# A change to a kernel

A Trainium2 kernel in raw Bass. Each change is traced through the code before it is run; then its result is given, and at the end why.

## The inputs

From the reference program:

~~~python
kernel_name = 'mk_prb_d1_jaxref_r8_4bef2e'
_drawn_inputs = setup_inputs
def setup_inputs(seed: int=0):
    np.random.seed(seed)
    _w = jnp.asarray
    def _L0_attn_setup():
        import jax, jax.numpy as jnp
        import numpy as np
        N_HEAD = 16
        HEAD_SIZE = 128
        EMBED = 128
        MULTI_HEAD_SIZE = HEAD_SIZE // N_HEAD
        B, S = (4, 256)
        key = jax.random.key(seed)
        k1, k2, k3, k4 = jax.random.split(key, 4)
        x = jax.random.normal(k1, (B, S, EMBED), dtype=jnp.float32)
        w_qkv = jax.random.normal(k2, (3 * HEAD_SIZE, EMBED), dtype=jnp.float32) * 0.02
        w_proj = jax.random.normal(k3, (EMBED, HEAD_SIZE), dtype=jnp.float32) * 0.02
        b_proj = jax.random.normal(k4, (EMBED,), dtype=jnp.float32) * 0.02
        return {'x': x, 'w_qkv': w_qkv, 'w_proj': w_proj, 'b_proj': b_proj}
    _L0_attn_in = _L0_attn_setup()
    def _L0_ffn_setup():
        import jax, jax.numpy as jnp
        import numpy as np
        D_IN, D_H, D_OUT = (128, 128, 128)
        D_MOE = 512
        N_EXPERTS = 8
        TOP_K = 2
        key = jax.random.key(seed)
        ks = jax.random.split(key, 10)
        s = lambda d: 1.0 / np.sqrt(d)
        x = jax.random.normal(ks[0], (2, 256, D_IN), dtype=jnp.float32)
        W_in = jax.random.normal(ks[1], (D_IN, D_H), dtype=jnp.float32) * s(D_IN)
        b_in = jnp.zeros((D_H,), jnp.float32)
        W_gate = jax.random.normal(ks[2], (D_H, N_EXPERTS), dtype=jnp.float32) * s(D_H)
        b_gate = jnp.zeros((N_EXPERTS,), jnp.float32)
        W1 = jax.random.normal(ks[3], (N_EXPERTS, D_H, D_MOE), dtype=jnp.float32) * s(D_H)
        b1 = jnp.zeros((N_EXPERTS, D_MOE), jnp.float32)
        W2 = jax.random.normal(ks[4], (N_EXPERTS, D_MOE, D_H), dtype=jnp.float32) * s(D_MOE)
        b2 = jnp.zeros((N_EXPERTS, D_H), jnp.float32)
        W_out = jax.random.normal(ks[5], (D_H, D_OUT), dtype=jnp.float32) * s(D_H)
        b_out = jnp.zeros((D_OUT,), jnp.float32)
        return {'x': x, 'W_in': W_in, 'b_in': b_in, 'W_gate': W_gate, 'b_gate': b_gate, 'W1': W1, 'b1': b1, 'W2': W2, 'b2': b2, 'W_out': W_out, 'b_out': b_out}
    _L0_ffn_in = _L0_ffn_setup()
    _d = {'L0_attn_x': _L0_attn_in['x'], 'L0_attn_w_qkv': _L0_attn_in['w_qkv'], 'L0_attn_w_proj': _L0_attn_in['w_proj'], 'L0_attn_b_proj': _L0_attn_in['b_proj'], 'L0_ffn_W_in': _L0_ffn_in['W_in'], 'L0_ffn_b_in': _L0_ffn_in['b_in'], 'L0_ffn_W_gate': _L0_ffn_in['W_gate'], 'L0_ffn_b_gate': _L0_ffn_in['b_gate'], 'L0_ffn_W1': _L0_ffn_in['W1'], 'L0_ffn_b1': _L0_ffn_in['b1'], 'L0_ffn_W2': _L0_ffn_in['W2'], 'L0_ffn_b2': _L0_ffn_in['b2'], 'L0_ffn_W_out': _L0_ffn_in['W_out'], 'L0_ffn_b_out': _L0_ffn_in['b_out']}
    _x0 = _d['L0_attn_x']
    _d['L0_attn_x'] = jax.random.normal(jax.random.fold_in(jax.random.key(seed), 1), (1, 2048, 128), dtype=_x0.dtype)
    del _x0
    return _d
def setup_inputs(seed=0):
    import zlib
    import numpy as np
    out = dict(_drawn_inputs(seed))
    spreads = {'L0_ffn_b_in': (0.0, 0.1),
     'L0_ffn_b_gate': (0.0, 0.1),
     'L0_ffn_b1': (0.0, 0.492),
     'L0_ffn_b2': (0.0, 0.356),
     'L0_ffn_b_out': (0.0, 0.1)}
    factors = {'L0_attn_w_qkv': 8.0, 'L0_attn_w_proj': 8.0, 'L0_attn_b_proj': 8.994}
    for name, (base, spread) in spreads.items():
        noise = np.random.default_rng([zlib.crc32(name.encode()), seed]).standard_normal(out[name].shape)
        drawn = base * np.exp(spread * noise) if base else spread * noise
        out[name] = jnp.asarray(drawn.astype(out[name].dtype))
    for name, factor in factors.items():
        out[name] = (out[name] * factor).astype(out[name].dtype)
    return out
~~~

## The kernel

This version passes the check below. Parts that the changes do not touch are left out, as marked.

~~~python
import concourse.bass as bass
from concourse import mybir
from contextlib import ExitStack
FP32 = mybir.dt.float32
FP32R = mybir.dt.float32r
I32 = mybir.dt.int32
U32 = mybir.dt.uint32
ALU = mybir.AluOpType
ACT = mybir.ActivationFunctionType
AX = mybir.AxisListType
def attention_moe_kernel(nc, x, w_qkv, w_proj, b_proj, w_in, b_in, w_gate, b_gate,
                         w1, b1, w2, b2, w_out, b_out, out):
    P = 128
    S, D = x.shape[1], x.shape[2]
    NT = S // P
    NE, _, DM = w1.shape
    HC = DM // P
    BK = 512
# ... lines 19 to 24 stand in the diff
    SCALE = 1.0 / float(D // HEADS) ** 0.5
    EPS = 1e-5
    LOWEST = -3.0e38
    ctx = ExitStack()
    with ctx:
        def sb(name, shape, dt=FP32):
            return ctx.enter_context(nc.sbuf_tensor(name, shape, dt))
        def sem(name):
            return ctx.enter_context(nc.semaphore(name))
# ... lines 34 to 36 left out
        xnT_hi = sb("xnT_hi", [P, S], FP32R)
        xnT_lo = sb("xnT_lo", [P, S], FP32R)
        v_hi = sb("v_hi", [P, NT, D], FP32R)
        v_lo = sb("v_lo", [P, NT, D], FP32R)
        q_hi = sb("q_hi", [P, BK], FP32R)
        q_lo = sb("q_lo", [P, BK], FP32R)
        probs = sb("probs", [P, S])
        pt_hi = sb("pt_hi", [P, 2, NT, 2 * P], FP32R)
# ... lines 45 to 50 left out
        mm_hi = sb("mm_hi", [P, D], FP32R)
        mm_lo = sb("mm_lo", [P, D], FP32R)
        vt_hi = sb("vt_hi", [P, 2, D], FP32R)
        vt_lo = sb("vt_lo", [P, 2, D], FP32R)
        gate_w = sb("gate_w", [P, 2, P], FP32R)
        wpT = sb("wpT", [P, D])
        wo_sb = sb("wo_sb", [P, D])
# ... lines 58 to 64 stand in the diff
        b1_col = sb("b1_col", [P, NE, HC])
        b2_sb = sb("b2_sb", [P, NE, D])
        stats = sb("stats", [P, NT, 6])
        mv = sb("mv", [P, NT, 2])
        veps = sb("veps", [P, NT])
        std = sb("std", [P, NT])
        rstd = sb("rstd", [P, NT])
        newton = sb("newton", [P, NT])
        nmr = sb("nmr", [P, NT])
# ... lines 74 to 82 left out
        both = sb("both", [P, NT, NE])
# ... lines 84 to 105 left out
        xgT_hi = sb("xgT_hi", [P, BK], FP32R)
        xgT_lo = sb("xgT_lo", [P, BK], FP32R)
# ... lines 108 to 114 left out
        t_rows = w2_sb[:, S:2 * S].rearrange("p (j d) -> p j d", d=D)
# ... lines 116 to 120 left out
        moeT = w2_sb[:, S:2 * S]
        midT = oT_all[:, NT // 2:NT, :].rearrange("p (b c) n -> p b c n", b=2)
        b1_rows = mid[0:NE * HC, 0, 0:P]
        def raw(ap):
            return ap.bitcast(FP32)
        ps_s = ctx.enter_context(nc.psum_tensor("ps_s", [P, NR, BK], FP32))
        ps_t = ctx.enter_context(nc.psum_tensor("ps_t", [P, 2, BK], FP32))
# ... lines 128 to 134 stand in the diff
            pT_done pt_hi_ready pt_lo_ready pv_done oT_copied
            route_link gap_ready e2_ready both_ready prefix_done slots_ready experts_ready scattered
            w1_split w2_loaded xn_act_ready ln_bias_ready w1_hi_ready
            xg_loaded xgT_done xgT_hi_ready xgT_lo_ready l1_done l1_copied midT_done midT_ready
            y_done y_ready combined moe_link moeT_done moeT_ready
# ... lines 140 to 145 left out
        def expert_of(eng, first, n):
            _, values = nc.values_load_multi_w_load_instructions(
                texp[0:1, bass.ds(first, n)], engines=[eng.engine], min_val=0, max_val=NE - 1,
                skip_runtime_bounds_check_because="a count of experts that is clamped to the last one")
            return list(values)
# ... lines 151 to 161 stand in the diff
            xv = x.rearrange("o (p j) e -> p (o j) e", p=P)
# ... lines 163 to 177 stand in the diff
            sp.dma_start(w2v[:, 0:NE // 2], w2_src[:, 0:NE // 2]).then_inc(Z["w2_loaded"], 16)
            xg_src = slots_in.rearrange("(t p) d -> p t d", p=P)
            y_dst = slots_out.rearrange("(t p) d -> p t d", p=P)
            def load_xg(b):
                sp.dma_start(xg[:, :, :], xg_src[:, bass.ds(b * TB, TB), :]).then_inc(Z["xg_loaded"], 16)
            def store_y(b, h):
                sp.wait_ge(Z["y_ready"], b * TB + (2 * h + 2))
                sp.dma_start(y_dst[:, bass.ds(b * TB + 2 * h, 2), :], y_sb[:, 2 * h:2 * h + 2, :]).then_inc(s_y[h], 16)
            sp.wait_ge(Z["scattered"], 16 * TOPK * NT)
            sp.wait_ge(Z["w1_split"], NE)
# ... lines 188 to 191 left out
            with sp.Fori(0, MB - 2) as b:
                store_y(b, 0)
                sp.wait_ge(Z["xgT_done"], b + 2)
# ... lines 195 to 200 left out
            for r in range(NR):
                sp.wait_ge(Z["out_added"], r + 1)
                sp.dma_start(ov[:, TB * r:TB * (r + 1), :], x_sb[:, TB * r:TB * (r + 1), :]).then_inc(Z["stored"], 16)
# ... lines 204 to 212 stand in the diff
                      allow_small_or_imprecise_dtypes=True).then_inc(Z["consts"], 1)
            pool.iota(thr[:, :], pattern=[[P, NT]], base=0, channel_multiplier=0,
# ... lines 215 to 227 stand in the diff
                pool.wait_ge(Z["w1_hi_ready"], e + 1)
                pool.tensor_tensor(w1_lo[:, e, :], w1_raw[:, e % 2, :], raw(w1_hi[:, e, :]),
                                   ALU.subtract).then_inc(Z["w1_split"], 1)
            pool.wait_ge(Z["zeroed"], 32)
            pool.wait_ge(Z["slots_ready"], 1)
            pool.wait_ge(Z["rows_ready"], NT // 2)
            for j in range(NT):
# ... lines 235 to 241 stand in the diff
            pool.wait_ge(Z["x_biased"], 1)
            pool.tensor_tensor(x_sb[:, :, :], x_sb[:, :, :], bsum[:, 0:1, :].to_broadcast([P, NT, D]),
                               ALU.add).then_inc(Z["x_biased"], 1)
            for h in range(2):
                pool.wait_ge(s_y[h], 16 * MB)
            pool.wait_ge(Z["y_done"], MT)
# ... lines 248 to 255 left out
        def _(act):
            act.preload_act_table(ACT.Sqrt)
            wv_ = w_qkv.rearrange("(t p) e -> p t e", p=P)
            act.dma_start(w_raw[:, 0:3, :], wv_).then_inc(Z["w_loaded"], 16)
            act.dma_start(w_raw[:, 3, :], w_proj).then_inc(Z["w_loaded"], 16)
            act.dma_start(w_raw[:, 4, :], w_in).then_inc(Z["w_loaded"], 16)
            act.dma_start(wo_sb[:, :], w_out).then_inc(Z["w_loaded"], 16)
            act.dma_start(wg_sb[:, :], w_gate).then_inc(Z["w_loaded"], 16)
            act.dma_start(bin_col[:, :], b_in.rearrange("(p a) -> p a", a=1)).then_inc(Z["w_loaded"], 16)
            act.dma_start(b1_rows, b1.rearrange("e (c p) -> (e c) p", p=P)).then_inc(Z["w_loaded"], 16)
            def rows(v, n):
# ... lines 267 to 279 stand in the diff
            act.activation(vt_hi[:, 1, :], w_raw[:, 4, :], ACT.Copy).then_inc(Z["w_hi_ready"], 1)
            act.activation(mm_hi[:, :], ps_m[:, 0:D], ACT.Copy).then_inc(Z["w_hi_ready"], 1)
            act.activation(b1_col[:, :, :].rearrange("p e c -> p (e c)"), ps_m[:, 3 * D:3 * D + NE * HC],
                           ACT.Copy).then_inc(Z["w_hi_ready"], 1)
            def normalise(r):
                if r >= 2:
                    act.wait_ge(Z["xT_done"], r - 1)
# ... lines 287 to 300 stand in the diff
            for r in range(NR):
# ... lines 302 to 323 stand in the diff
                    if tr:
                        if b == 0 and (c - 1) % 2 == 0 and not (exact(it) and i < 5):
                            act.wait_ge(Z["pv_done"], it * 2 + ((c - 1) // 2 - 1))
                        act.wait_ge(Z["pT_done"], (i - 1) * NR + (b + 1))
                        act.activation(pt_hi[:, (c - 1) // 2 % 2, TB * b:TB * (b + 1), P * ((c - 1) % 2):P * ((c - 1) % 2 + 1)],
                                       ps_t[:, b % 2, :].rearrange("k (c q) -> k c q", q=P),
                                       ACT.Copy).then_inc(Z["pt_hi_ready"], 1)
                    if scores:
                        if b == 0:
                            act.wait_ge(Z["neg_max_ready"], i + 1)
                        act.activation(probs[:, BK * b:BK * (b + 1)], ps_s[:, b, :], ACT.Exp,
                                       bias=neg_max[:, c % 2:c % 2 + 1],
                                       accum_out=sums[:, bass.ds(i * NR + b, 1)]).then_inc(Z["exp_done"], 1)
                    if between[b]:
                        between[b]()
            def copy_o(g):
# ... lines 340 to 353 stand in the diff
            step(0, 5)
            step(0, 6, between=(None, None, lambda: xgT_split(0), None))
            copy_o(1)
            def moe_relu(b, u, e):
# ... lines 358 to 361 left out
                for c in range(HC):
                    act.activation(midT[:, (u - 1) % 2, c, :], ps_t[:, (u - 1) % 2, P * c:P * (c + 1)], ACT.Relu,
                                   bias=b1_col[:, bass.ds(e, 1), c]).then_inc(Z["midT_ready"], 1)
# ... lines 365 to 376 left out
            def attention_group(it):
# ... lines 378 to 382 left out
                step(it, 6)
                copy_o(it * 2 + 1)
            with act.Fori(1, NR - 1) as it:
                attention_group(it)
            step(NR - 1, 3)
            step(NR - 1, 4, scores=False)
# ... lines 389 to 395 stand in the diff
            count = {"ln": 0, "route": 0, "sums": 0}
            def link(key, inst):
                count[key] += 1
# ... lines 399 to 429 stand in the diff
                for j in range(TB * r, TB * r + 2):
# ... lines 431 to 441 stand in the diff
            dve.tensor_tensor(mm_lo[:, :], ps_m[:, 0:D], raw(mm_hi[:, :]), ALU.subtract).then_inc(Z["w_lo_ready"], 1)
            for r in range(NR):
# ... lines 444 to 467 stand in the diff
                    for b in range(NR):
                        dve.wait_ge(Z["scores_done"], i * NR + (b + 1))
                        dve.tensor_reduce(bank_max[:, c % 2, b:b + 1], ps_s[:, b, :], AX.X, ALU.max).then_inc(Z["part_max"], 1)
                        if early[b]:
                            early[b]()
                    dve.wait_ge(Z["part_max"], (i + 1) * NR)
                    dve.tensor_reduce(neg_max[:, c % 2:c % 2 + 1], bank_max[:, c % 2, :], AX.X, ALU.max,
                                      negate=True).then_inc(Z["neg_max_ready"], 1)
                for b in range(NR):
                    if tr:
                        G = (c - 1) // 2 % 2
                        at = (slice(None), G, slice(TB * b, TB * (b + 1)), slice(P * ((c - 1) % 2), P * ((c - 1) % 2 + 1)))
                        dve.wait_ge(Z["pt_hi_ready"], (i - 1) * NR + (b + 1))
                        dve.tensor_tensor(pt_lo[at], ps_t[:, b % 2, :].rearrange("k (c q) -> k c q", q=P),
                                          raw(pt_hi[at]), ALU.subtract).then_inc(Z["pt_lo_ready"], 1)
                    if between[b]:
                        between[b]()
            def bc_e(t):
                return t[:, :].unsqueeze(2).to_broadcast([P, NT, NE])
            def route(make, *at, **how):
                if count["route"]:
                    dve.wait_ge(Z["route_link"], count["route"])
                make(*at, **how).then_inc(Z["route_link"], 1)
                count["route"] += 1
            desc_b = desc[:, :].unsqueeze(1).to_broadcast([P, NT, NE])
            every = (slice(None),) * 3
            def pick_first(one):
                route(dve.tensor_tensor, eq[every], eq[every], desc_b, ALU.mult)
                route(dve.tensor_reduce, pick[:, :], eq[every], AX.X, ALU.max)
# ... lines 497 to 503 stand in the diff
                route(dve.tensor_reduce, top1[:, :], lg[every], AX.X, ALU.max)
            def route_first():
                route(dve.tensor_tensor, eq[every], lg[every], bc_e(top1), ALU.is_equal)
                pick_first(one1)
            def route_second():
# ... lines 509 to 512 left out
                dve.tensor_tensor(gap[:, :], top2[:, :], top1[:, :], ALU.subtract).then_inc(Z["gap_ready"], 1)
            def route_both():
# ... lines 515 to 518 left out
            def route_counts():
# ... lines 520 to 525 left out
            def route_tiles():
# ... lines 527 to 531 left out
            def route_bases():
# ... lines 533 to 537 left out
            def route_slots():
# ... lines 539 to 546 left out
            def route_experts():
                route(dve.tensor_tensor, cmp[every], tile_no[:, :].unsqueeze(2).to_broadcast([P, MT, NE]),
                      tiles_c[:, :].unsqueeze(1).to_broadcast([P, MT, NE]), ALU.is_ge)
                route(dve.tensor_reduce, texp_f[:, :], cmp[every], AX.X, ALU.add)
                dve.wait_ge(Z["route_link"], count["route"])
                dve.tensor_scalar(texp[:, :], texp_f[:, :], float(NE - 1), None, ALU.min).then_inc(Z["experts_ready"], 1)
            def route_gates():
                dve.wait_ge(Z["e2_ready"], 1)
# ... lines 555 to 565 stand in the diff
            step(0, 5)
            step(0, 6, between=(None, None, lambda: xgT_low(0), None))
            def l1_copy(b, u):
# ... lines 569 to 572 left out
                dve.tensor_copy(mid[:, u % 2, :], ps_s[:, u % 2, :]).then_inc(Z["l1_copied"], 1)
# ... lines 574 to 611 left out
            with dve.Fori(1, NR - 1) as it:
                for n in range(TB):
                    j = it * ZB + (2 * n - ZB)
                    step(it, 3 + n, early=(None, None, None, (lambda: q_low(it + 2)) if n == 0 else None),
                         between=(None, None, lambda: weigh(j, 2 * n, it - 1), lambda: combine(j, 2 * n)))
# ... lines 617 to 625 left out
            for r in range(NR):
# ... lines 627 to 629 left out
                dve.tensor_tensor(o_sb[:, r % 2, :, :], ps_t[:, r % 2, :].rearrange("q (j d) -> q j d", d=D),
                                  rinv[:, TB * r:TB * (r + 1)].unsqueeze(2).to_broadcast([P, TB, D]),
                                  ALU.mult).then_inc(Z["o_ready"], 1)
# ... lines 633 to 636 left out
        def _(pe):
            def product(dst, lhs, rhs, start=True, stop=True):
                (lh, ll), (rh, rl) = lhs, rhs
                pe.matmul(dst, lh, rh, start=start, stop=False)
                pe.matmul(dst, lh, rl, start=False, stop=False)
# ... lines 642 to 648 stand in the diff
            pe.transpose(ps_m[:, 3 * D:3 * D + NE * HC], b1_rows, ident[0:NE * HC, 0:NE * HC])
            pe.transpose(ps_m[:, D:2 * D], w_raw[:, 2, :], ident[:, :]).then_inc(Z["wT_done"], 1)
            pe.transpose(ps_o[:, 0:D], w_raw[:, 3, :], ident[:, :])
            pe.wait_ge(Z["winT_ready"], 1)
            pe.matmul(ps_o[:, D:D + NE], winT, wg_sb[:, :], start=True, stop=True)
            pe.matmul(ps_o[:, D + NE:D + 2 * NE], bin_col[:, 0:1].to_broadcast([P, P]), wg_sb[:, :],
                      start=True, stop=True).then_inc(Z["gate_done"], 1)
            def xn_transpose(r):
                pe.wait_ge(Z["xn_ready"], 2 * (r + 1))
                pe.wait_ge(Z["xn_act_ready"], 2 * (r + 1))
# ... lines 659 to 685 stand in the diff
                    pe.wait_ge(Z["xgT_lo_ready"], b)
# ... lines 687 to 693 stand in the diff
                        pe.wait_ge(Z["q_lo_ready"], it + (c // TB + 1))
                    for b in range(NR):
                        if not (exact(it) and i < 1):
# ... lines 697 to 704 stand in the diff
                half = (c - 3) % 2
                for b in range(NR):
                    if halfway is not None and b == NR // 2:
                        halfway()
                    if tr:
                        if not scores:
                            pe.wait_ge(Z["exp_done"], (i - 1) * NR + (b + 1))
                        if not (exact(it) and i == 1 and b < 2):
                            pe.wait_ge(Z["pt_lo_ready"], (i - 1) * NR + (b - 1))
                        for k in range(TB):
                            at = BK * b + P * k
                            last = pe.transpose(ps_t[:, b % 2, P * k:P * (k + 1)], probs[:, at:at + P], ident[:, :])
                        last.then_inc(Z["pT_done"], 1)
                    if pv:
                        if b == 0 and half == 0:
                            pe.wait_ge(Z["pt_lo_ready"], (g + 1) * (2 * NR))
                            if not (exact(it) and it == 0 and c < 5):
                                pe.wait_ge(Z["oT_copied"], g)
                        G = (c - 3) // 2 % 2
                        for k in range(2):
                            ch = half * (NT // 2) + 2 * b + k
                            last = product(ps_o[:, 0:2 * P], (v_hi[:, ch, :], v_lo[:, ch, :]),
# ... lines 727 to 742 stand in the diff
            step(0, 4)
            step(0, 5)
            step(0, 6, halfway=lambda: xg_transpose(0))
            def layer1(b, u, experts):
                e = experts[u]
                if u == 0:
                    pe.wait_ge(Z["xgT_lo_ready"], b + 1)
                at = slice(P * u, P * (u + 1))
                w1e = [t[:, bass.ds(e, 1), :].rearrange("p a h -> p (a h)") for t in (w1_hi, w1_lo)]
                product(ps_s[:, u % 2, :], (xgT_hi[:, at], xgT_lo[:, at]), w1e).then_inc(Z["l1_done"], 1)
            def mid_transpose(b, u):
                i = b * TB + u
                pe.wait_ge(Z["l1_copied"], i)
                for k in range(HC):
                    last = pe.transpose(ps_t[:, (u - 1) % 2, P * k:P * (k + 1)], mid[:, (u - 1) % 2, P * k:P * (k + 1)], ident[:, :])
                last.then_inc(Z["midT_done"], 1)
            def layer2(b, u, e):
# ... lines 760 to 763 left out
                for k in range(HC):
                    last = pe.matmul(ps_s[:, 2 + u % 2, 0:D], midT[:, u % 2, k, :],
# ... lines 766 to 803 left out
            for r in range(NR):
                pe.wait_ge(Z["exp_done"], NT * NR)
                for k in range(TB):
                    last = pe.transpose(ps_s[:, r, P * k:P * (k + 1)], moe[:, TB * r + k, :], ident[:, :])
# ... lines 808 to 812 left out
            def o_transpose(r):
                if r >= 2:
                    pe.wait_ge(Z["o_ready"], r - 1)
                for k in range(TB):
                    last = pe.transpose(ps_t[:, r % 2, P * k:P * (k + 1)], oT_all[:, TB * r + k, :], ident[:, :])
# ... lines 818 to 820 left out
            for r in range(NR):
                for k in range(TB):
# ... lines 823 to 826 left out
                    last = pe.matmul(dst, o_sb[:, r % 2, k, :], wpT[:, :], start=False, stop=True)
# ... lines 828 to 851 left out
~~~

## The check

Each version is built for the chip and then run in the instruction-level simulator with its race detector on. The run must end, and the outputs must be finite and agree with the reference within bounds. A version can fail by a data race, a semaphore race, a deadlock, NaN or inf, wrong values, a read of memory that it has not written, or a refusal by the build. The simulator fills memory that was never written with NaN and refuses most reads of bytes that still belong to an earlier tile.

## Change 1, to the kernel above

~~~diff
--- before.py
+++ after.py
@@ -19,6 +19,7 @@
     NR = S // BK
     TB = BK // P
     TOPK = 2
+    WARM = 14
     MT = -(-(TOPK * NT + NE - 1) // TB) * TB
     MB = MT // TB
     HEADS = 16
@@ -58,7 +59,7 @@
         ident = sb("ident", [P, P])
         tri = sb("tri", [P, P])
         ones = sb("ones", [P, P])
-        bsum = sb("bsum", [P, 3, D])
+        bsum = sb("bsum", [P, 2, D])
         bin_col = sb("bin_col", [P, 1])
         wg_sb = sb("wg_sb", [P, NE])
         bg_sb = sb("bg_sb", [P, NE])
@@ -128,7 +129,7 @@
         ps_o = ctx.enter_context(nc.psum_tensor("ps_o", [P, BK], FP32))
         ps_m = ctx.enter_context(nc.psum_tensor("ps_m", [P, BK], FP32))
         Z = {n: sem(n) for n in """
-            w_loaded b_loaded consts zero_ready zeroed ln_link ln_std_in std_ready ln_ready xn_ready
+            w_loaded b_loaded consts ones_ready zero_ready zeroed ln_link ln_std_in std_ready ln_ready xn_ready
             xT_done xT_hi xT_lo wT_done w_hi_ready w_lo_ready winT_ready gate_done gate_ready x_biased
             vt_done v_hi_ready v_lo_ready rows_ready logits_done
             q_done q_hi_ready q_lo_ready scores_done part_max neg_max_ready exp_done
@@ -151,11 +152,11 @@
         def exact(it):
             return isinstance(it, int)
         def vt_bank(n):
-            return ps_s[:, n % NR, :].rearrange("p (j t d) -> p j t d", j=2, t=2)
-        def moeT_view(r):
-            return moeT.rearrange("d (j p) -> d p j", p=P)[:, 32 * r:32 * (r + 1), :]
-        def moeT_bank(r):
-            return ps_s[:, r, :].rearrange("d (p j) -> d p j", j=NT)
+            return ps_t[:, n % 2, :].rearrange("p (j t d) -> p j t d", j=2, t=2)
+        PG = P // NR
+        def q_view(t):
+            return t[:, :].rearrange("e (p j) -> e j p", j=NT)
+        q_psum = ps_m[:, :].rearrange("e (j p) -> e j p", j=NT)
         block = ctx.enter_context(nc.Block())
         @block.sync
         def _(sp):
@@ -163,15 +164,15 @@
             for r in range(NR):
                 sp.dma_start(x_sb[:, TB * r:TB * (r + 1), :], xv[:, TB * r:TB * (r + 1), :]).then_inc(s_x[r], 16)
             sp.wait_ge(Z["w_loaded"], 16 * 7)
-            zero = pt_hi[:, 0, :, :].rearrange("p a b -> p (a b)").bitcast(FP32)
+            zero = pt_hi[:, 1, :, :].rearrange("p a b -> p (a b)").bitcast(FP32)
             zv = slots_in.rearrange("(b p r) d -> b p (r d)", p=P, b=2)
             for e in range(NE):
                 if e >= 2:
                     sp.wait_ge(Z["w1_split"], e - 1)
                 sp.dma_start(w1_raw[:, e % 2, :], w1[e]).then_inc(s_w1[e % 2], 16)
-                if e in (NE // 2, NE // 2 + 2):
+                if e in (NE // 2 - 1, NE // 2 + 1):
                     sp.wait_ge(Z["zero_ready"], 1)
-                    sp.dma_start(zv[e // 2 - NE // 4], zero[:, 0:MT // 2 * D]).then_inc(Z["zeroed"], 16)
+                    sp.dma_start(zv[e // 2 - 1], zero[:, 0:MT // 2 * D]).then_inc(Z["zeroed"], 16)
             w2_src = w2.rearrange("e (c p) d -> p e c d", p=P)
             sp.wait_ge(Z["w_lo_ready"], 2)
             sp.wait_ge(Z["gate_done"], 1)
@@ -204,9 +205,7 @@
             sp.wait_ge(Z["stored"], 16 * NR)
         @block.gpsimd
         def _(pool):
-            pool.memset(raw(pt_hi[:, 0, :, :]), 0.0).then_inc(Z["zero_ready"], 1)
             pool.memset(ident[:, :], 0.0).then_inc(Z["consts"], 1)
-            pool.memset(ones[:, :], 1.0).then_inc(Z["consts"], 1)
             pool.memset(first_tile[:, :, :], 1.0).then_inc(Z["consts"], 1)
             pool.memset(raw(gate_w[:, :, :]), 0.0).then_inc(Z["consts"], 1)
             pool.iota(desc[:, :], pattern=[[-1, NE]], base=NE, channel_multiplier=0,
@@ -215,13 +214,15 @@
                       allow_small_or_imprecise_dtypes=True).then_inc(Z["consts"], 1)
             pool.iota(tile_no[:, :], pattern=[[1, MT]], base=0, channel_multiplier=0,
                       allow_small_or_imprecise_dtypes=True).then_inc(Z["consts"], 1)
-            pool.wait_ge(Z["consts"], 7)
+            pool.wait_ge(Z["consts"], 6)
+            pool.wait_ge(Z["ones_ready"], 1)
             pool.affine_select(out=ident[:, :], in_=ident[:, :], compare_op=ALU.not_equal, fill=1.0,
                                base=0, pattern=[[-1, P]], channel_multiplier=1).then_inc(Z["consts"], 1)
             pool.affine_select(out=tri[:, :], in_=ones[:, :], compare_op=ALU.is_gt, fill=0.0,
                                base=0, pattern=[[1, P]], channel_multiplier=-1).then_inc(Z["consts"], 1)
             pool.affine_select(out=first_tile[:, :, :], in_=first_tile[:, :, :], compare_op=ALU.is_gt, fill=0.0,
                                base=0, pattern=[[0, NE], [1, NT]], channel_multiplier=0).then_inc(Z["consts"], 1)
+            pool.memset(raw(pt_hi[:, 1, :, :]), 0.0).then_inc(Z["zero_ready"], 1)
             for e in range(NE):
                 pool.wait_ge(s_w1[e % 2], 16 * (e // 2 + 1))
                 pool.tensor_copy(w1_hi[:, e, :], w1_raw[:, e % 2, :]).then_inc(Z["w1_hi_ready"], 1)
@@ -235,7 +236,7 @@
                 for s in (slot1, slot2):
                     pool.indirect_dma_start(out=slots_in, out_offset=bass.IndirectOffsetOnAxis(ap=s[:, j:j + 1], axis=0),
                                             in_=t_rows[:, j, :], in_offset=None).then_inc(Z["scattered"], 16)
-            pool.wait_ge(Z["b_loaded"], 16 * 5)
+            pool.wait_ge(Z["b_loaded"], 16 * 4)
             pool.wait_ge(Z["xn_ready"], NT // 2)
             pool.wait_ge(Z["xn_act_ready"], NT // 2)
             pool.tensor_tensor(bsum[:, 0, :], bsum[:, 0, :], bsum[:, 1, :], ALU.add).then_inc(Z["x_biased"], 1)
@@ -267,13 +268,13 @@
                 return v.rearrange("(a n) -> a n", a=1).to_broadcast([P, n])
             act.dma_start(bsum[:, 0, :], rows(b_proj, D)).then_inc(Z["b_loaded"], 16)
             act.dma_start(bsum[:, 1, :], rows(b_out, D)).then_inc(Z["b_loaded"], 16)
-            act.dma_start(bsum[:, 2, :], rows(b_in, D)).then_inc(Z["b_loaded"], 16)
             act.dma_start(bg_sb[:, :], rows(b_gate, NE)).then_inc(Z["b_loaded"], 16)
             act.dma_start(b2_sb[:, :, :].rearrange("p e d -> p (e d)"),
                           b2.rearrange("(a e) d -> a (e d)", a=1).to_broadcast([P, NE * D])).then_inc(Z["b_loaded"], 16)
-            act.wait_ge(Z["ln_std_in"], 1)
-            act.activation(std[:, :], veps[:, :], ACT.Sqrt).then_inc(Z["std_ready"], 1)
-            act.preload_act_table(ACT.Exp)
+            for h in range(2):
+                at = slice(NT // 2 * h, NT // 2 * (h + 1))
+                act.wait_ge(Z["ln_std_in"], h + 1)
+                act.activation(std[:, at], veps[:, at], ACT.Sqrt).then_inc(Z["std_ready"], 1)
             act.wait_ge(Z["wT_done"], 1)
             act.activation(winT, ps_m[:, 2 * D:3 * D], ACT.Copy).then_inc(Z["winT_ready"], 1)
             act.activation(vt_hi[:, 0, :], ps_m[:, D:2 * D], ACT.Copy).then_inc(Z["w_hi_ready"], 1)
@@ -287,14 +288,16 @@
                 for j in range(TB * r + 2, TB * (r + 1)):
                     act.activation(xn[:, r % 2, j % TB, :], x_sb[:, j, :], ACT.Identity, bias=nmr[:, j:j + 1],
                                    scale=rstd[:, j:j + 1]).then_inc(Z["xn_act_ready"], 1)
-            xh = xnT_hi[:, :].rearrange("e (p j) -> e j p", j=NT)
             def xT_high(r):
                 act.wait_ge(Z["xT_done"], r + 1)
-                act.activation(xh[:, TB * r:TB * (r + 1), :], ps_s[:, r, :].rearrange("e (j p) -> e j p", p=P),
-                               ACT.Copy).then_inc(Z["xT_hi"], 1)
-            def v_high(n):
+                act.activation(xnT_hi[:, BK * r:BK * (r + 1)], ps_s[:, r, :], ACT.Copy).then_inc(Z["xT_hi"], 1)
+            def vt_high(n):
                 act.wait_ge(Z["vt_done"], n + 1)
                 act.activation(v_hi[:, 2 * n:2 * n + 2, :], vt_bank(n)[:, :, 0, :], ACT.Copy).then_inc(Z["v_hi_ready"], 1)
+                act.activation(t_rows[:, 2 * n:2 * n + 2, :], vt_bank(n)[:, :, 1, :], ACT.Copy).then_inc(Z["rows_ready"], 1)
+            def q_split(n):
+                act.wait_ge(Z["q_done"], n)
+                act.activation(q_view(q_hi), q_psum, ACT.Copy, scale=SCALE).then_inc(Z["q_hi_ready"], 1)
             act.wait_ge(Z["ln_bias_ready"], 1)
             normalise(0)
             normalise(1)
@@ -302,22 +305,23 @@
                 xT_high(r)
                 if r == 0:
                     act.wait_ge(Z["gate_done"], 1)
-                    act.wait_ge(Z["consts"], 10)
+                    act.wait_ge(Z["consts"], 9)
                     act.activation(gate_w[:, :, 0:NE], ps_o[:, D:D + NE].unsqueeze(1).to_broadcast([P, 2, NE]),
                                    ACT.Copy).then_inc(Z["gate_ready"], 1)
                     act.activation(wpT[:, :], ps_o[:, 0:D], ACT.Copy).then_inc(Z["gate_ready"], 1)
+                    act.wait_ge(Z["ln_bias_ready"], 2)
                 if r + 2 < NR:
                     normalise(r + 2)
-            for n in range(NT // 2):
-                v_high(n)
-            def q_split(n):
-                act.wait_ge(Z["q_done"], n)
-                act.activation(q_hi[:, :], ps_m[:, :], ACT.Copy, scale=SCALE).then_inc(Z["q_hi_ready"], 1)
+                if r >= 1:
+                    vt_high(r - 1)
+            q_split(1)
+            act.preload_act_table(ACT.Exp)
+            vt_high(3)
             def xgT_split(b):
                 act.wait_ge(Z["xgT_done"], b + 1)
                 if not (exact(b) and b < 1):
                     act.wait_ge(Z["l1_done"], b * TB)
-                act.activation(xgT_hi[:, :], ps_m[:, :], ACT.Copy).then_inc(Z["xgT_hi_ready"], 1)
+                act.activation(xgT_hi[:, :], ps_m[:, :], ACT.Identity, bias=bin_col[:, 0:1]).then_inc(Z["xgT_hi_ready"], 1)
             def step(it, c, scores=True, tr=True, between=(None,) * NR):
                 i = it * TB + c
                 for b in range(NR):
@@ -340,14 +344,15 @@
                 act.wait_ge(Z["pv_done"], g + 1)
                 act.activation(oT_all[:, bass.ds(g * 2, 2), :], ps_o[:, 0:2 * P].rearrange("p (a b) -> p a b", a=2),
                                ACT.Copy).then_inc(Z["oT_copied"], 1)
-            q_split(1)
-            act.wait_ge(Z["zeroed"], 32)
-            step(0, 0, tr=False)
+            vt_high(4)
+            vt_high(5)
+            step(0, 0, tr=False, between=(lambda: vt_high(6), lambda: vt_high(7), None, None))
+            step(0, 1)
             act.wait_ge(Z["gap_ready"], 1)
             act.activation(e2[:, :], gap[:, :], ACT.Exp).then_inc(Z["e2_ready"], 1)
-            step(0, 1)
             step(0, 2)
             q_split(2)
+            act.wait_ge(Z["zeroed"], 32)
             step(0, 3)
             step(0, 4)
             copy_o(0)
@@ -389,7 +394,7 @@
             copy_o(NT // 2 - 2)
             for r in range(NR):
                 act.wait_ge(Z["moeT_done"], r + 1)
-                act.activation(moeT_view(r), moeT_bank(r), ACT.Copy).then_inc(Z["moeT_ready"], 1)
+                act.activation(moeT[:, BK * r:BK * (r + 1)], ps_s[:, r, :], ACT.Copy).then_inc(Z["moeT_ready"], 1)
             copy_o(NT // 2 - 1)
         @block.vector
         def _(dve):
@@ -399,31 +404,30 @@
                 s = Z[key + "_link"]
                 inst.then_inc(s, 1)
                 dve.wait_ge(s, count[key])
-            for r in range(NR):
+            dve.memset(ones[:, :], 1.0).then_inc(Z["ones_ready"], 1)
+            def ln_stats(r):
                 dve.wait_ge(s_x[r], 16)
                 for j in range(TB * r, TB * (r + 1)):
                     dve.bn_stats(stats[:, j, :], x_sb[:, j, :]).then_inc(Z["ln_link"], 1)
-                if r > 0:
-                    dve.wait_ge(Z["ln_link"], TB * r)
-                    for j in range(TB * (r - 1), TB * r):
-                        dve.bn_aggr(mv[:, j, :], stats[:, j, :])
-            count["ln"] = NT
-            dve.wait_ge(Z["ln_link"], NT)
-            for j in range(NT - TB, NT):
-                last = dve.bn_aggr(mv[:, j, :], stats[:, j, :])
-            link("ln", last)
-            link("ln", dve.tensor_scalar(veps[:, :], mv[:, :, 1], EPS, None, ALU.add))
-            dve.tensor_scalar(newton[:, :], veps[:, :], -0.5, None, ALU.mult).then_inc(Z["ln_std_in"], 1)
-            dve.wait_ge(Z["std_ready"], 1)
-            link("ln", dve.reciprocal(rstd[:, :], std[:, :]))
-            link("ln", dve.tensor_tensor(nmr[:, :], rstd[:, :], rstd[:, :], ALU.mult))
-            link("ln", dve.tensor_tensor(newton[:, :], newton[:, :], nmr[:, :], ALU.mult))
-            link("ln", dve.scalar_tensor_tensor(out=rstd[:, :], in0=newton[:, :], scalar=1.5, in1=rstd[:, :],
-                                                op0=ALU.add, op1=ALU.mult))
-            dve.scalar_tensor_tensor(out=nmr[:, :], in0=mv[:, :, 0], scalar=-1.0, in1=rstd[:, :],
-                                     op0=ALU.mult, op1=ALU.mult).then_inc(Z["ln_bias_ready"], 1)
-            xh = raw(xnT_hi[:, :]).rearrange("e (p j) -> e j p", j=NT)
-            xl = xnT_lo[:, :].rearrange("e (p j) -> e j p", j=NT)
+                    count["ln"] += 1
+            def ln_aggregate(h):
+                dve.wait_ge(Z["ln_link"], count["ln"])
+                for j in range(NT // 2 * h, NT // 2 * (h + 1)):
+                    last = dve.bn_aggr(mv[:, j, :], stats[:, j, :])
+                at = slice(NT // 2 * h, NT // 2 * (h + 1))
+                link("ln", last)
+                link("ln", dve.tensor_scalar(veps[:, at], mv[:, at, 1], EPS, None, ALU.add))
+                dve.tensor_scalar(newton[:, at], veps[:, at], -0.5, None, ALU.mult).then_inc(Z["ln_std_in"], 1)
+            def ln_scale(h):
+                at = slice(NT // 2 * h, NT // 2 * (h + 1))
+                dve.wait_ge(Z["std_ready"], h + 1)
+                link("ln", dve.reciprocal(rstd[:, at], std[:, at]))
+                link("ln", dve.tensor_tensor(nmr[:, at], rstd[:, at], rstd[:, at], ALU.mult))
+                link("ln", dve.tensor_tensor(newton[:, at], newton[:, at], nmr[:, at], ALU.mult))
+                link("ln", dve.scalar_tensor_tensor(out=rstd[:, at], in0=newton[:, at], scalar=1.5, in1=rstd[:, at],
+                                                    op0=ALU.add, op1=ALU.mult))
+                dve.scalar_tensor_tensor(out=nmr[:, at], in0=mv[:, at, 0], scalar=-1.0, in1=rstd[:, at],
+                                         op0=ALU.mult, op1=ALU.mult).then_inc(Z["ln_bias_ready"], 1)
             def normalise(r):
                 if r >= 2:
                     dve.wait_ge(Z["xT_done"], r - 1)
@@ -431,11 +435,28 @@
                     dve.tensor_scalar(xn[:, r % 2, j % TB, :], x_sb[:, j, :], mv[:, j, 0:1], rstd[:, j:j + 1],
                                       ALU.subtract, ALU.mult).then_inc(Z["xn_ready"], 1)
             def xT_low(r):
+                at = slice(BK * r, BK * (r + 1))
                 dve.wait_ge(Z["xT_hi"], r + 1)
-                dve.tensor_tensor(xl[:, TB * r:TB * (r + 1), :], ps_s[:, r, :].rearrange("e (j p) -> e j p", p=P),
-                                  xh[:, TB * r:TB * (r + 1), :], ALU.subtract).then_inc(Z["xT_lo"], 1)
+                dve.tensor_tensor(xnT_lo[:, at], ps_s[:, r, :], raw(xnT_hi[:, at]), ALU.subtract).then_inc(Z["xT_lo"], 1)
+            def v_low(n):
+                dve.wait_ge(Z["v_hi_ready"], n + 1)
+                dve.wait_ge(Z["rows_ready"], n + 1)
+                dve.tensor_tensor(v_lo[:, 2 * n:2 * n + 2, :], vt_bank(n)[:, :, 0, :], raw(v_hi[:, 2 * n:2 * n + 2, :]),
+                                  ALU.subtract).then_inc(Z["v_lo_ready"], 1)
+            def q_low(n):
+                dve.wait_ge(Z["q_hi_ready"], n)
+                dve.scalar_tensor_tensor(out=q_view(q_lo), in0=q_psum, scalar=SCALE, in1=raw(q_view(q_hi)),
+                                         op0=ALU.mult, op1=ALU.subtract).then_inc(Z["q_lo_ready"], 1)
+            ln_stats(0)
+            ln_stats(1)
+            ln_aggregate(0)
+            ln_stats(2)
+            ln_scale(0)
             normalise(0)
             normalise(1)
+            ln_stats(3)
+            ln_aggregate(1)
+            ln_scale(1)
             dve.wait_ge(Z["w_hi_ready"], 4)
             dve.tensor_tensor(vt_lo[:, 0, :], ps_m[:, D:2 * D], raw(vt_hi[:, 0, :]), ALU.subtract)
             dve.tensor_tensor(vt_lo[:, 1, :], w_raw[:, 4, :], raw(vt_hi[:, 1, :]), ALU.subtract).then_inc(Z["w_lo_ready"], 1)
@@ -444,24 +465,17 @@
                 xT_low(r)
                 if r == 0:
                     dve.wait_ge(Z["gate_ready"], 2)
-                    dve.wait_ge(Z["b_loaded"], 16 * 5)
+                    dve.wait_ge(Z["b_loaded"], 16 * 4)
                     dve.tensor_tensor(gate_w[:, 0, NE:2 * NE], ps_o[:, D:D + NE], raw(gate_w[:, 0, 0:NE]), ALU.subtract)
                     dve.tensor_tensor(gate_b[:, :], ps_o[:, D + NE:D + 2 * NE], bg_sb[:, :], ALU.add).then_inc(Z["w_lo_ready"], 1)
                 if r + 2 < NR:
                     normalise(r + 2)
-            for n in range(NT // 2):
-                dve.wait_ge(Z["v_hi_ready"], n + 1)
-                dve.tensor_tensor(v_lo[:, 2 * n:2 * n + 2, :], vt_bank(n)[:, :, 0, :], raw(v_hi[:, 2 * n:2 * n + 2, :]),
-                                  ALU.subtract).then_inc(Z["v_lo_ready"], 1)
-                dve.tensor_tensor(t_rows[:, 2 * n:2 * n + 2, :], vt_bank(n)[:, :, 1, :],
-                                  bsum[:, 2:3, :].to_broadcast([P, 2, D]), ALU.add).then_inc(Z["rows_ready"], 1)
-            def q_low(n):
-                dve.wait_ge(Z["q_hi_ready"], n)
-                dve.scalar_tensor_tensor(out=q_lo[:, :], in0=ps_m[:, :], scalar=SCALE, in1=raw(q_hi[:, :]),
-                                         op0=ALU.mult, op1=ALU.subtract).then_inc(Z["q_lo_ready"], 1)
+                if r >= 1:
+                    v_low(r - 1)
             def xgT_low(b):
                 dve.wait_ge(Z["xgT_hi_ready"], b + 1)
-                dve.tensor_tensor(xgT_lo[:, :], ps_m[:, :], raw(xgT_hi[:, :]), ALU.subtract).then_inc(Z["xgT_lo_ready"], 1)
+                dve.scalar_tensor_tensor(out=xgT_lo[:, :], in0=ps_m[:, :], scalar=bin_col[:, 0:1], in1=raw(xgT_hi[:, :]),
+                                         op0=ALU.add, op1=ALU.subtract).then_inc(Z["xgT_lo_ready"], 1)
             def step(it, c, scores=True, tr=True, early=(None,) * NR, between=(None,) * NR):
                 i = it * TB + c
                 if scores:
@@ -497,7 +511,7 @@
                 route(dve.tensor_tensor, one[every], eq[every], bc_e(pick), ALU.is_equal)
             def route_logits():
                 dve.wait_ge(Z["logits_done"], 1)
-                dve.wait_ge(Z["consts"], 10)
+                dve.wait_ge(Z["consts"], 9)
                 parts = ps_o[:, 0:2 * NT * NE].rearrange("p (j t e) -> p j t e", t=2, e=NE)
                 route(dve.tensor_tensor, lg[every], parts[:, :, 1, :], gate_b[:, :].unsqueeze(1).to_broadcast([P, NT, NE]), ALU.add)
                 route(dve.tensor_tensor, lg[every], parts[:, :, 0, :], lg[every], ALU.add)
@@ -555,11 +569,15 @@
                 route(dve.tensor_scalar, den[:, :], e2[:, :], 1.0, None, ALU.add)
                 route(dve.reciprocal, gate1[:, :], den[:, :])
                 route(dve.tensor_tensor, gate2[:, :], e2[:, :], gate1[:, :], ALU.mult)
+            def v_lows(*ns):
+                for n in ns:
+                    v_low(n)
             q_low(1)
+            v_low(3)
             route_logits()
-            route_first()
-            step(0, 0, tr=False, between=(route_second, route_both, None, None))
-            step(0, 1, early=(None, None, None, route_counts), between=(route_tiles, route_bases, route_slots, None))
+            step(0, 0, tr=False, early=(route_first, None, None, None),
+                 between=(lambda: v_lows(4, 5), route_second, lambda: v_lows(6, 7), route_both))
+            step(0, 1, early=(route_counts, route_tiles, route_bases, route_slots))
             step(0, 2, between=(route_experts, route_gates, None, None))
             step(0, 3, early=(None, None, None, lambda: q_low(2)))
             step(0, 4)
@@ -642,7 +660,10 @@
                 return pe.matmul(dst, ll, rh, start=False, stop=stop)
             def xnT(cols):
                 return xnT_hi[:, cols], xnT_lo[:, cols]
-            pe.wait_ge(Z["consts"], 10)
+            pe.wait_ge(Z["ones_ready"], 1)
+            for k in range(WARM):
+                pe.matmul(ps_o[:, 0:P], ones[:, :], ones[:, :], start=True, stop=True)
+            pe.wait_ge(Z["consts"], 9)
             pe.wait_ge(Z["w_loaded"], 16 * 7)
             pe.transpose(ps_m[:, 2 * D:3 * D], w_raw[:, 4, :], ident[:, :])
             pe.matmul(ps_m[:, 0:D], w_raw[:, 0, :], w_raw[:, 1, :], start=True, stop=True)
@@ -659,27 +680,40 @@
                 for j in range(TB):
                     last = pe.transpose(ps_s[:, r, P * j:P * (j + 1)], xn[:, r % 2, j, :], ident[:, :])
                 last.then_inc(Z["xT_done"], 1)
-            for r in range(NR):
-                xn_transpose(r)
-            pe.wait_ge(Z["xT_lo"], NR)
-            pe.wait_ge(Z["w_lo_ready"], 3)
-            for n in range(NT // 2):
-                if n >= NR:
-                    pe.wait_ge(Z["v_lo_ready"], n - NR + 1)
-                    pe.wait_ge(Z["rows_ready"], n - NR + 1)
-                for k in range(2):
-                    j = 2 * n + k
+            def logits(r):
+                pe.wait_ge(Z["xT_lo"], r + 1)
+                for j in range(TB * r, TB * (r + 1)):
                     xh, xl = xnT(slice(P * j, P * (j + 1)))
-                    last = product(vt_bank(n)[:, k, :, :].rearrange("p t d -> p (t d)"), (xh, xl),
-                                   [t[:, :, :].rearrange("p t d -> p (t d)") for t in (vt_hi, vt_lo)])
-                    if k == 1:
-                        last.then_inc(Z["vt_done"], 1)
                     g = slice(2 * NE * j, 2 * NE * j + P)
                     pe.matmul(ps_o[:, g], xh, gate_w[:, 0, :], start=True, stop=False)
                     last = pe.matmul(ps_o[:, g], xl, gate_w[:, 1, :], start=False, stop=True)
-            last.then_inc(Z["logits_done"], 1)
+                return last
+            def values(n):
+                if n >= 2:
+                    pe.wait_ge(Z["v_lo_ready"], n - 1)
+                    pe.wait_ge(Z["rows_ready"], n - 1)
+                for k in range(2):
+                    j = 2 * n + k
+                    last = product(vt_bank(n)[:, k, :, :].rearrange("p t d -> p (t d)"), xnT(slice(P * j, P * (j + 1))),
+                                   [t[:, :, :].rearrange("p t d -> p (t d)") for t in (vt_hi, vt_lo)])
+                last.then_inc(Z["vt_done"], 1)
             def q_project(it):
-                product(ps_m[:, :], (mm_hi[:, :], mm_lo[:, :]), xnT(bass.ds(it * BK, BK))).then_inc(Z["q_done"], 1)
+                x4 = [t[:, :].rearrange("e (j p) -> e j p", p=P)[:, :, bass.ds(it * PG, PG)] for t in (xnT_hi, xnT_lo)]
+                product(q_psum, (mm_hi[:, :], mm_lo[:, :]), x4).then_inc(Z["q_done"], 1)
+            xn_transpose(0)
+            xn_transpose(1)
+            pe.wait_ge(Z["w_lo_ready"], 3)
+            logits(0)
+            values(0)
+            xn_transpose(2)
+            logits(1)
+            values(1)
+            xn_transpose(3)
+            logits(2)
+            values(2)
+            logits(3).then_inc(Z["logits_done"], 1)
+            q_project(0)
+            values(3)
             def xg_transpose(b):
                 pe.wait_ge(Z["xg_loaded"], (b + 1) * 16)
                 if not (exact(b) and b == 0):
@@ -687,7 +721,7 @@
                 for k in range(TB):
                     last = pe.transpose(ps_m[:, P * k:P * (k + 1)], xg[:, k, :], ident[:, :])
                 last.then_inc(Z["xgT_done"], 1)
-            def step(it, c, scores=True, tr=True, pv=True, q_next=None, then=None, halfway=None):
+            def step(it, c, scores=True, tr=True, pv=True, q_next=None, halfway=None):
                 i = it * TB + c
                 if scores:
                     if c % TB == 0:
@@ -697,8 +731,6 @@
                             pe.wait_ge(Z["exp_done"], (i - 1) * NR + (b + 1))
                         product(ps_s[:, b, :], (q_hi[:, P * (c % TB):P * (c % TB + 1)], q_lo[:, P * (c % TB):P * (c % TB + 1)]),
                                 xnT(slice(BK * b, BK * (b + 1)))).then_inc(Z["scores_done"], 1)
-                if then is not None:
-                    then()
                 if q_next is not None:
                     q_project(q_next)
                 g = it * 2 + ((c - 3) // 2)
@@ -727,16 +759,18 @@
                                            (pt_hi[:, G, ch, :], pt_lo[:, G, ch, :]), start=(ch == 0), stop=(ch == NT - 1))
                         if ch == NT - 1:
                             last.then_inc(Z["pv_done"], 1)
-            q_project(0)
-            pe.wait_ge(Z["v_lo_ready"], NT // 2)
-            pe.wait_ge(Z["rows_ready"], NT // 2)
-            step(0, 0, tr=False, pv=False)
             def prefix():
                 pe.wait_ge(Z["both_ready"], 1)
                 flat = both[:, :, :].rearrange("p j e -> p (j e)")
                 pe.matmul(ps_o[:, BK // 4:BK // 4 + NT * NE], tri[:, :], flat, start=True, stop=True)
                 pe.matmul(ps_o[:, BK // 2:BK // 2 + NT * NE], ones[:, :], flat, start=True, stop=True).then_inc(Z["prefix_done"], 1)
-            step(0, 1, pv=False, then=prefix)
+            step(0, 0, tr=False, pv=False)
+            for n in range(NR, NT // 2):
+                values(n)
+            prefix()
+            pe.wait_ge(Z["v_lo_ready"], NT // 2)
+            pe.wait_ge(Z["rows_ready"], NT // 2)
+            step(0, 1, pv=False)
             step(0, 2, pv=False)
             pe.wait_ge(Z["slots_ready"], 1)
             step(0, 3, q_next=1)
~~~

### Trace

1. Hunks in order:
- `WARM = 14`; `bsum` shrinks to two rows; new semaphore `ones_ready`.
- `vt_bank` moves from `ps_s` to the two `ps_t` banks; `moeT_view` goes; `q_view`, `q_psum`, `PG = 32` arrive.
- SP: the zero source becomes `pt_hi[:, 1]`, stored at e = 3 and 5.
- Pool: `ones` leaves for DVE, the zero memset moves later, counts become 6, and `b_loaded` becomes 64.
- ACT: no b_in row load; Sqrt in halves; linear `xT_high`; `vt_high` also writes `t_rows`; `bin_col` bias in `xgT_split`; the `zeroed` wait moves before `step(0, 3)`.
- DVE: layer norm in halves, `v_low`, `q_low`, `xgT_low`, routing placement.
- PE: warm matmuls, split `logits` and `values`, strided `q_project`, `prefix` after `step(0, 0)`.

2. Constants. Pool increments `consts` for ident, first_tile, gate_w, desc, thr and tile_no: 6, then three selects: 9. All printed waits say 6 or 9. `tri` reads `ones` after `ones_ready`, which DVE increments first. The PE warm matmuls wait for it too. They write `ps_o[:, 0:P]` with start=True; the later transpose overwrites it on the same queue. `b_loaded` has four transfers, 64, and both waits ask 64.

3. Zero block. NT = 16, MT = 40, so the source needs 20*128 = 2560 words of the 4096 in `pt_hi[:, 1]`. e = 3 gives `zv[0]`, e = 5 gives `zv[1]`. SP waits `zero_ready`, which Pool raises before its w1 loop, so no cycle forms. Could ACT overwrite the block too soon? Its index is `(c - 1) // 2 % 2`: c = 1, 2 use half 0, and c = 3 is the first in half 1. `act.wait_ge(Z["zeroed"], 32)` stands directly before `step(0, 3)`.

4. Layer norm. `ln_stats(0)`, `ln_stats(1)` bring `ln_link` to 8; aggregate waits 8, then links 9 and 10. `ln_stats(2)` adds four, so `ln_scale(0)` links wait 15 to 18. `ln_stats(3)` reaches 22, and aggregate(1) waits 22. The Trainium skill says a same-engine read after write is unsafe on VectorE without a semaphore; each dependent pair here is linked, and newton is covered by `ln_std_in` then `std_ready`. ACT Sqrt of half 1 needs DVE `normalise(0)` and `normalise(1)` done, which need nothing from ACT. ACT waits `ln_bias_ready` 2 before `normalise(2)`. Column halves are disjoint.

5. PE prologue. `logits(0)` overwrites `ps_o` columns 0 to 175, which hold wpT and gate sources. `w_lo_ready` 3 comes after `gate_ready` 2 and DVE's own gate reads, so the bank is free. Tile j writes 16j to 16j+127, ascending, with each two-matmul group closed before the next start. `q_project(0)` overwrites `ps_m`; ACT's copies precede `w_hi_ready` 4 and DVE's precede `w_lo_ready` 2.

6. Does the interleave stall? ACT r=1 waits `vt_done` 1 after `xT_high(1)` and `normalise(3)`; PE reaches `values(0)` needing `xT_lo` 1. `values(1)` needs `xn_transpose(2)`, fed by `normalise(2)`, and `xT_lo` 2; `normalise(2)` and `xT_lo` 2 both come before DVE's `v_low(0)` wait. `xn_transpose(3)` needs `normalise(3)`, also issued before it. `values(2)` waits `v_lo_ready` 1. `logits(3)` waits `xT_lo` 4, which precedes `v_low(2)`. `q_project(0)` precedes `values(3)`, and both readers take q first. It flows.

7. Second stretch. PE `step(0, 0)` has no `exp_done` wait at i = 0, so all four scores issue. `values(4)` needs three lows and `values(5)` four (`v_low(3)`); ACT then takes 4 and 5. `values(6)` needs `v_low(4)`, in DVE's `between[0]` after the reductions; `values(7)` needs `v_low(5)`. ACT takes 6 and 7 between Exps, DVE after `route_second`, then `both_ready`, then `prefix`. DVE's `route_counts` is in `step(0, 1)`, after PE's `prefix`. ACT's e2 follows its `step(0, 1)`; `route_gates` is in DVE's `step(0, 2)`. No cycle.

8. `ps_t` banks. `values(n)` waits `v_lo_ready` n-1 and `rows_ready` n-1; n = 2 waits for `v_low(0)`, which itself waits for both ACT copies. `step(0, 1)` transposes into these banks after both counts reach 8. The bank collision the Trainium skill describes for two engines in one bank and quadrant is excluded, because DVE reads only after ACT's `rows_ready`. `prefix` writes `ps_o` after the logits were read, and PV at c = 3 waits `pt_lo_ready` 8, behind the routing reads.

9. Token order. x is loaded as `(p j)`, so column 128j+p of the new xnT is token 16p+j. Keys and `v_hi[:, j]` share that order, so the PV sum over keys is unchanged. Queries: `x4` picks p in 32it to 32it+31 as (j, p), and `q_view` stores at 16p+j, giving tokens 512it onward in natural order as before. 16*32 = 512 columns fill one bank. Scores read natural queries, so `sums`, `rinv` and `oT_all` keep their meaning.

10. MoE order. Logits, slots and `t_rows` tile j now all belong to tokens 16p+j, hence so does `moe`. Previously `moeT_view` permuted natural order to (j p); now the transpose arrives in (j p) and a linear copy suffices.

11. b_in. It left `t_rows` and enters after the xg transpose, where partitions are features, so `bin_col[:, 0:1]` is the right scalar. The hi part rounds ps+b and the lo part is ps+b minus hi. `bin_col` is covered by `w_loaded` 112 through PE. Gate bias still uses `bin_col` times w_gate.

12. Aliasing. `t_rows` lies in `w2_sb[:, S:2*S]` and is now written while `xn` is still live for r = 3. Where `xn` is declared is left out, so an overlap there, or with `pt_hi[:, 1]`, is not established by printed lines. The first-half w2 load after `w_lo_ready` 2 was already possible before xn was dead, which only excludes the first half.

13. Weighing: no fault follows from the printed lines. The riskiest new access is PE's reuse of the two `ps_t` banks, closed by `pe.wait_ge(Z["v_lo_ready"], n - 1)` with its `rows_ready` partner, and before `step(0, 1)` by the waits for `NT // 2`. The forecast is a pass, with the unseen placement of `xn` as the remaining doubt.

Verdict before the run: it passes the check (chance of passing: 80 in 100).

### Result

The version passed the check.

## Why change 1 passed

A near version failed with a data race:

~~~text
PsumBankConflict: PSUM bank conflict (core 0): DVE READ(ps_t) and the earlier Activation READ(ps_t) both use PSUM bank 4, partitions 0-31, and nothing orders them: the earlier instruction is Activation instruction #32 and engine DVE is only synchronized with Activation instructions through #31.
Prior Instruction I-442 : ACT Activation out=[dt.float32@w2_sb_set+2048:[[4096, 128], [1, 256]]] in=[dt.float32@ps_t_set+128:[[1024, 128], [256, 2], [1, 128]], 0, 1, 0] func=ActivationFunctionType.Copy  update:S[rows_ready]++1
[cut]
~~~

From that version to this one:

~~~diff
--- before.py
+++ after.py
@@ -441,4 +441,5 @@
             def v_low(n):
                 dve.wait_ge(Z["v_hi_ready"], n + 1)
+                dve.wait_ge(Z["rows_ready"], n + 1)
                 dve.tensor_tensor(v_lo[:, 2 * n:2 * n + 2, :], vt_bank(n)[:, :, 0, :], raw(v_hi[:, 2 * n:2 * n + 2, :]),
                                   ALU.subtract).then_inc(Z["v_lo_ready"], 1)
~~~

The riskiest place is the pair of `ps_t` banks. `vt_bank(n)` now uses `ps_t[:, n % 2, :]`. ACT's `vt_high` copies the bank twice, first raising `v_hi_ready` and then `rows_ready`, and DVE's `v_low` reads the same bank. Before the change DVE did the row copy itself, so its wait on `v_hi_ready` put it behind ACT's only read of that values result.

Now `dve.wait_ge(Z["rows_ready"], n + 1)` orders DVE behind the second ACT copy. The near version lacks that line. Its message names DVE READ(ps_t) against Activation instruction #32, I-442, which updates `rows_ready` and reads `ps_t` at offset 128 (the t = 1 half) into `w2_sb` at 2048, the start of `t_rows`. That is `vt_high(0)`. DVE was synchronized only through #31, likely the `v_hi` copy. The DVE instruction is likely `v_low(0)`.

The deciding rule is in the message and in the Trainium skill's PSUM page: two engines in one bank and quadrant must be ordered, read against read included.

PE's reuse of a bank is closed by `pe.wait_ge(Z["v_lo_ready"], n - 1)` with its `rows_ready` partner, and before `step(0, 1)` by both waits for `NT // 2`, which is 8.

On a chip. No chip run of this version is shown, and a pass in the simulator leaves that open.

The trace in hindsight. The forecast was right. Step 8 decided it: it names the read-against-read hazard and says DVE reads only after ACT's `rows_ready`, exactly the line the near version lacks, though it does not quote it. Step 4 is false where it says `normalise(0)` and `normalise(1)` "need nothing from ACT": they read `rstd`, built in `ln_scale(0)` after its wait for `std_ready` 1. No cycle follows, since ACT raises that count before it waits for `ln_std_in` 2. Step 12 rested on left-out lines, the placement of `xn`; the pass shows no fault there in the simulator. The part of step 8 on `ps_o` and "the routing reads" also leans on routing bodies that are left out.

To carry over. When a second read of a PSUM bank moves from one engine to another, check that the engine reading next waits for the last copy out of that bank, not only for the copy whose result it needs.
